# A change to a kernel

A Trainium2 kernel in raw Bass. Each change is traced through the code before it is run; then its result is given, and at the end why.

## The inputs

From the reference program:

~~~python
kernel_name = 'mk_perceiver_d2_seqx_r4_59ca26'
~~~

The reference program's inputs, by name, type and shape:

~~~text
x: float32 [4, 256, 256]
ctx_1024: float32 [4, 4096, 256]
mask_BxSxS2_ik1: int32 [4, 256, 4096]
L0_xattn_Wq: float32 [1024, 256]
L0_xattn_bq: float32 [1024]
L0_xattn_Wk: float32 [1024, 256]
L0_xattn_bk: float32 [1024]
L0_xattn_Wv: float32 [1024, 256]
L0_xattn_bv: float32 [1024]
L0_xattn_Wo: float32 [256, 1024]
L0_xattn_bo: float32 [256]
L0_attn_in_w: float32 [1024, 256]
L0_attn_conv_w: float32 [512, 1, 4]
L0_attn_conv_b: float32 [512]
L0_attn_xproj_w: float32 [48, 512]
L0_attn_dt_w: float32 [512, 16]
L0_attn_dt_b: float32 [512]
L0_attn_A_log: float32 [512, 16]
L0_attn_D: float32 [512]
L0_attn_out_w: float32 [256, 512]
L0_ffn_norm_gamma: float32 [256]
L0_ffn_slot_norm_gamma: float32 [256]
L0_ffn_slot_embeds: float32 [8, 128, 256]
L0_ffn_w1: float32 [8, 256, 1024]
L0_ffn_b1: float32 [8, 1024]
L0_ffn_w2: float32 [8, 1024, 256]
L0_ffn_b2: float32 [8, 256]
L1_xattn_Wq: float32 [256, 256]
L1_xattn_bq: float32 [256]
L1_xattn_Wk: float32 [256, 256]
L1_xattn_bk: float32 [256]
L1_xattn_Wv: float32 [256, 256]
L1_xattn_bv: float32 [256]
L1_xattn_Wo: float32 [256, 256]
L1_xattn_bo: float32 [256]
L1_attn_Wq: float32 [256, 256]
L1_attn_bq: float32 [256]
L1_attn_Wk: float32 [256, 256]
L1_attn_bk: float32 [256]
L1_attn_Wv: float32 [256, 256]
L1_attn_bv: float32 [256]
L1_attn_Wo: float32 [256, 256]
L1_attn_bo: float32 [256]
L1_ffn_w_gate: float32 [768, 256]
L1_ffn_w_up: float32 [768, 256]
L1_ffn_w_down: float32 [256, 768]
~~~

## The kernel

This version passes the check below. Parts that the changes do not touch are left out, as marked.

~~~python
from collections import namedtuple
from contextlib import ExitStack
import concourse.bass as bass
from concourse import mybir
F32 = mybir.dt.float32
F32R = mybir.dt.float32r
BF16 = mybir.dt.bfloat16
I32 = mybir.dt.int32
ALU = mybir.AluOpType
ACT = mybir.ActivationFunctionType
AX = mybir.AxisListType
P = 128
# ... lines 13 to 18 left out
QT = S // P
# ... lines 20 to 47 left out
def setup(k):
    k.X = k.sb("x_residual", [P, NT, D])
    k.PS = k.ctx.enter_context(k.nc.psum_tensor("psum", [P, 8, BANK], F32))
# ... lines 51 to 61 left out
    k.io = k.sems("io", "x_in x_out constants cleared")
# ... lines 63 to 67 left out
    k.pool.memset(k.eps[:], LN_EPS).then_inc(k.io.cleared, 1)
    k.pool.wait_ge(k.io.cleared, 1)
# ... lines 70 to 119 left out
def wide_tiles(k, scope):
# ... lines 121 to 136 left out
    t["A"], t["M"] = sb("a", [P, KD, D]), sb("m", [P, KD, D])
# ... lines 138 to 141 left out
    t["neg"], t["total"], t["rinv"] = sb("neg_max", [P, NT]), sb("sum", [P, NT]), sb("rsum", [P, NT])
# ... lines 143 to 146 left out
def wide_sems(k, clear):
    s = k.sems("xw", "wqk biases bo wvo mask wide bias_dot a_pe a vec_pe vec q_pe q_raw q_hi q_lo small_pe "
                     "small ctx_hi ctx_lo scores filled kept peak neg exp total rinv turned et_act et_dve z_pe z "
# ... lines 150 to 202 left out
def wide_pe(k, t, s, ctxT_in, ctxN_in):
    pe, PS, HK = k.pe, k.PS, XW_HK
# ... lines 205 to 235 left out
    def added(i):
        pe.wait_ge(s.zt, i + 1)
        if i:
            pe.wait_ge(s.x, i)
        for c in range(KD):
            last = pe.matmul(PS[:, 7, 0:D], t["zT"][:, c, :], t["M"][:, c, :], start=(c == 0), stop=(c == KD - 1))
        last.then_inc(s.o_pe, 1)
    def weighted(i):
        b = i // QT
        for c in range(CH):
            if c + 1 < CH:
                turn(i, c + 1)
            if i and c == 1:
                z_turned(i - 1)
            if i and c == 3:
                added(i - 1)
            pe.wait_ge(s.et_dve if c % 2 else s.et_act, 4 * i + c // 2 + 1)
            if i % QT == 0:
                pe.wait_ge(ctxN_in[c], 16 * (b + 1))
            if c == 0 and i:
                pe.wait_ge(s.z, i)
            for j in range(JC):
                last = pe.matmul(PS[:, 5, 0:D], t["ET"][:, c % 2, j, :], t["ctxN"][:, c, j, :],
                                 start=(c + j == 0), stop=(c == CH - 1 and j == JC - 1))
            last.then_inc(s.z_pe, 1)
    yt_pe(k, 0, 0)
    pe.wait_ge(s.wqk, 32)
    folded(t["wq"], t["wk"]).then_inc(s.a_pe, 1)
    pe.wait_ge(s.biases, 48)
    pe.wait_ge(s.bias_dot, 2)
    for c in range(KD):
        for col, left, right in ((c, t["wk"], t["bq"]), (KD + c, t["wq"], t["bk"])):
            for h in range(HK):
                pe.matmul(PS[:, 5, col:col + 1], left[:, h, c * P:(c + 1) * P], right[:, h:h + 1],
                          start=(h == 0), stop=(h == HK - 1))
    pe.matmul(PS[:, 5, 4:5], k.ones[:], t["dot"][:], start=True, stop=True).then_inc(s.vec_pe, 1)
    pe.wait_ge(s.a, 1)
    for half in range(TOK // BANK):
        wait_yt(k, pe, 0, half + 1)
        for c in range(KD):
            if half:
                pe.wait_ge(s.q_raw, KD * (half - 1) + c + 1)
            for kd in range(KD):
                last = pe.matmul(PS[:, 6 + c, :], t["A"][:, kd, c * P:(c + 1) * P],
                                 k.YT[:, kd, half * BANK:(half + 1) * BANK], start=(kd == 0), stop=(kd == KD - 1))
            last.then_inc(s.q_pe, 1)
    pe.wait_ge(s.vec, 1)
    for q in range(NT):
        for kd in range(KD):
            last = pe.matmul(PS[:, 5, q:q + 1], k.YT[:, kd, q * P:(q + 1) * P], t["u"][:, kd:kd + 1],
                             start=(kd == 0), stop=(kd == KD - 1))
    last.then_inc(s.small_pe, 1)
    pe.wait_ge(s.q_lo, 4)
    for i in range(NT):
        for c in range(CH):
            if i and c == CH - 1:
                turn(i - 1, 0)
            scores(i, c)
        if i:
            weighted(i - 1)
            continue
        pe.wait_ge(s.wvo, 32)
        folded(t["wv"], t["wo"]).then_inc(s.m_pe, 1)
        pe.wait_ge(s.small, 1)
        pe.wait_ge(s.wide, 1)
        for h in range(HK):
            last = pe.matmul(PS[:, 5, 0:D], t["bvB"][:, h, :], t["wo"][:, h, :], start=(h == 0), stop=(h == HK - 1))
        last.then_inc(s.row_pe, 1)
        pe.wait_ge(s.m, 1)
        pe.wait_ge(s.row, 1)
    turn(NT - 1, 0)
    weighted(NT - 1)
    z_turned(NT - 1)
    added(NT - 1)
def wide_act(k, t, s, ctxT_in, ctxN_in):
    act, PS, d = k.act, k.PS, k.dram
    def et_copy(i, c):
        act.wait_ge(s.turned, CH * i + c + 1)
        if CH * i + c >= 2:
            act.wait_ge(s.z_pe, CH * i + c - 1)
        act.copy(t["ET"][:, 0, :, :], PS[:, 3, :].rearrange("p (j q) -> p j q", j=JC)).then_inc(s.et_act, 1)
    def exponentials(i, piece):
        if piece == 0:
            act.wait_ge(s.neg, i + 1)
            if i >= 2:
                act.wait_ge(s.rinv, i - 1)
        part = t["E"][:, i % 2, piece * S2 // XW_PIECES:(piece + 1) * S2 // XW_PIECES]
        act.activation(part, part, ACT.Exp, bias=t["neg"][:, i:i + 1],
                       accum_out=t["sums"][:, i % 2, piece:piece + 1]).then_inc(s.exp, 1)
    def weighted(i):
        for c in range(CH):
            if c + 1 < CH and c % 2:
                et_copy(i, c + 1)
            if i + 1 < NT and CH - 2 - XW_PIECES <= c < CH - 2:
                exponentials(i + 1, c - (CH - 2 - XW_PIECES))
        act.wait_ge(s.z_pe, CH * (i + 1))
        act.wait_ge(s.rinv, i + 1)
        if i:
            act.wait_ge(s.zt_pe, i)
        act.mul(t["z"][:], PS[:, 5, 0:D], t["rinv"][:, i:i + 1]).then_inc(s.z, 1)
    for n in ("bq", "bk", "bv"):
        act.dma_start(t[n][:], d["L0_xattn_" + n]).then_inc(s.biases, 16)
    act.dma_start(t["bo"][:], d["L0_xattn_bo"].rearrange("(a d) -> a d", a=1).partition_broadcast(P)).then_inc(s.bo, 16)
    norm_act(k, 0)
    yt_act(k, 0)
    act.wait_ge(s.vec, 1)
    for half in range(TOK // BANK):
        for c in range(KD):
            act.wait_ge(s.q_pe, KD * half + c + 1)
            if half:
                act.wait_ge(s.q_lo, KD * (half - 1) + c + 1)
            act.activation(t["q_raw"][:, c, :], PS[:, 6 + c, :], ACT.Identity, bias=t["cq"][:, c:c + 1],
                           scale=XW_SCALE).then_inc(s.q_raw, 1)
    act.wait_ge(s.small, 2)
    for i in range(NT):
        if i == 1:
            act.wait_ge(s.row, 1)
        if i >= 2:
            act.wait_ge(s.turned, CH * (i - 1))
        act.activation(t["E"][:, i % 2, :], k.zero[:, 0:1].to_broadcast([P, S2]), ACT.Identity,
                       bias=t["fill"][:, i:i + 1]).then_inc(s.filled, 1)
        if i:
            et_copy(i - 1, 0)
            weighted(i - 1)
        else:
            for piece in range(XW_PIECES):
                exponentials(0, piece)
    et_copy(NT - 1, 0)
    weighted(NT - 1)
def wide_dve(k, t, s, ctxT_in, ctxN_in):
    dve, PS, HK = k.dve, k.PS, XW_HK
    def split_high(b, c):
        dve.wait_ge(ctxT_in[c], 16 * (b + 1))
        if b:
            dve.wait_ge(s.scores, CH * (QT * b - 1) + c + 1)
            dve.wait_ge(s.stored, 32 * CH * b)
        dve.tensor_copy(t["ctxT"][:, c, 0, :, :], t["raw"](b, c)).then_inc(s.ctx_hi, 1)
    def scores(i):
        dve.wait_ge(s.filled, i + 1)
        dve.wait_ge(s.mask, 16 * (i + 1))
        for c in range(CH):
            n, cols = CH * i + c, slice(c * BANK, (c + 1) * BANK)
            dve.wait_ge(s.scores, n + 1)
            dve.copy_predicated(t["E"][:, i % 2, cols], t["mask"][:, cols], PS[:, n % 3, :]).then_inc(s.kept, 1)
            dve.wait_ge(s.kept, n + 1)
            dve.tensor_reduce(t["peaks"][:, i % 2, c:c + 1], t["E"][:, i % 2, cols], AX.X, ALU.max).then_inc(s.peak, 1)
    def row_peak(i):
        dve.wait_ge(s.peak, CH * (i + 1))
        dve.tensor_reduce(t["neg"][:, i:i + 1], t["peaks"][:, i % 2, :], AX.X, ALU.max, negate=True).then_inc(s.neg, 1)
    def reciprocal_sum(i):
        dve.wait_ge(s.exp, XW_PIECES * (i + 1))
        dve.tensor_reduce(t["total"][:, i:i + 1], t["sums"][:, i % 2, :], AX.X, ALU.add).then_inc(s.total, 1)
        dve.wait_ge(s.total, i + 1)
        dve.reciprocal(t["rinv"][:, i:i + 1], t["total"][:, i:i + 1]).then_inc(s.rinv, 1)
    def et_copy(i, c):
        dve.wait_ge(s.turned, CH * i + c + 1)
        if CH * i + c >= 2:
            dve.wait_ge(s.z_pe, CH * i + c - 1)
        dve.tensor_copy(t["ET"][:, 1, :, :], PS[:, 4, :].rearrange("p (j q) -> p j q", j=JC)).then_inc(s.et_dve, 1)
    def z_turned(i):
        dve.wait_ge(s.zt_pe, i + 1)
        if i:
            dve.wait_ge(s.o_pe, i)
        dve.tensor_copy(t["zT"][:], PS[:, 6, 0:D].rearrange("p (c q) -> p c q", c=KD)).then_inc(s.zt, 1)
    def added(i):
        dve.wait_ge(s.o_pe, i + 1)
        dve.wait_ge(s.plus, i + 1)
        dve.tensor_tensor(k.X[:, i, :], k.X[:, i, :], PS[:, 7, 0:D], ALU.add).then_inc(s.x, 1)
# ... lines 404 to 429 left out
    dve.tensor_reduce(t["dot"][:], t["biases"][:], AX.X, ALU.add).then_inc(s.bias_dot, 1)
    dve.wait_ge(s.a_pe, 1)
    dve.tensor_copy(t["A"][:], PS[:, 4, :].rearrange("p (c n) -> p c n", c=KD)).then_inc(s.a, 1)
# ... lines 433 to 448 left out
    dve.tensor_scalar(t["small"][:], PS[:, 5, 0:NT], t["beta"][:, 0:1], -XW_SCALE, ALU.add, ALU.mult).then_inc(s.small, 1)
    dve.wait_ge(s.small, 1)
    dve.tensor_scalar(t["fill"][:], t["small"][:], XW_MASKED, None, ALU.add).then_inc(s.small, 1)
    for i in range(NT):
# ... lines 453 to 461 left out
        dve.tensor_tensor(t["rowC"][:], PS[:, 5, 0:D], t["bo"][:], ALU.add).then_inc(s.row, 1)
# ... lines 463 to 465 left out
def wide_pool(k, t, s, ctxT_in, ctxN_in):
# ... lines 467 to 473 left out
    for i in range(NT):
        k.pool.tensor_tensor(k.X[:, i, :], k.X[:, i, :], t["rowC"][:], ALU.add).then_inc(s.plus, 1)
# ... lines 476 to 493 left out
def context_tiles(k, scope):
    def sb(name, shape, dt=F32):
        return k.sb("ctx_" + name, shape, dt, scope)
    t = {"bk": sb("bk", [P, KD]), "wk2": sb("wk_words", [P, 2, KD, D], F32R), "wv2": sb("wv_words", [P, 2, KD, D], F32R),
         "minus": sb("minus_identity", [P, P], F32R), "chunk": sb("raw_weights", [P, KD, BANK]),
         "loaded": sb("chunk_words", [P, 2, 2, KD, BANK]), "keys": sb("k_words", [P, 2, 2, BANK], F32R),
         "V": sb("v", [P, D // XN_DH // 2, JC, 2, XN_DH + 1])}
# ... lines 501 to 515 left out
def context_sp(k, t, sems):
# ... lines 517 to 525 left out
    def store_keys(i, m):
        sp.wait_ge(kr[m], 2 * i + 2)
        for word in range(2):
            sp.dma_start(k.K_words[word, i // CH, m * P:(m + 1) * P, i % CH * BANK:(i % CH + 1) * BANK],
                         t["keys"][:, m, word, :].bitcast(F32)).then_inc(ks[m], 16)
    fetch(0)
    fetch(1)
    def step(n):
# ... lines 534 to 539 left out
        if sub == 3:
            sp.wait_ge(s.vc, 2 * i + 2)
            sp.dma_start(k.V_all[i // CH, i % CH],
                         t["V"][:].rearrange("p r j a n -> p r (j a n)")).then_inc(s.vs, 16)
    return Steps(step)
def context_pool(k, t, sems):
    s, pool = sems[0], k.pool
    pool.memset(t["V"][:, :, :, :, XN_DH], 1.0).then_inc(s.v_ones, 1)
# ... lines 548 to 553 left out
def context_pe(k, t, sems, bank, free):
    s, kp, kr, ks = sems
    pe, PS = k.pe, k.PS
    def keys(i, m):
        if i == 0:
            pe.wait_ge(s.words, 5)
        free("keys", i, m)
        wait_chunk(pe, s, i)
        products(k, PS[:, bank("keys", i, m), :], [[t["wk2"][:, a, kd, m * P:(m + 1) * P] for a in range(2)] for kd in range(KD)],
                 [[t["words"][:, i % 2, a, kd, :] for a in range(2)] for kd in range(KD)]).then_inc(kp[m], 1)
    def remainder(i, m):
        pe.wait_ge(kr[m], 2 * i + 1)
        pe.matmul(PS[:, bank("keys", i, m), :], t["minus"][:], t["keys"][:, m, 0, :], start=False, stop=True,
# ... lines 567 to 575 left out
    def step(n):
        i, sub = n // 4, n % 4
        if i in CTX_ALONE and sub < 2:
            keys(i, sub)
# ... lines 580 to 582 left out
        elif sub == 0:
            keys(i, 0)
        elif sub == 1:
            keys(i, 1)
# ... lines 587 to 593 left out
def context_act(k, t, sems, bank):
    s, kp, kr, ks = sems
    act = k.act
    def rounded(i, m, n):
# ... lines 598 to 600 left out
        act.activation(t["keys"][:, m, n, :], k.PS[:, bank("keys", i, m), :], ACT.Identity,
                       bias=t["bk"][:, m:m + 1]).then_inc(kr[m], 1)
    def values(i, pair):
# ... lines 604 to 608 left out
        for j in range(2):
            last = act.copy(t["V"][:, :, 2 * pair + j, :, 0:XN_DH],
# ... lines 611 to 670 left out
def mixer_numbers():
    at = 0
    def context(n):
        nonlocal at
        while at < n:
            MX_ORDER.append((("keys", "values")[at % 4 // 2], at // 4, at % 2))
# ... lines 677 to 692 left out
def mx_taken(s, cs, kind, n, part=0):
    if kind == "keys":
# ... lines 695 to 698 left out
def mixer_tiles(k, scope):
# ... lines 700 to 702 left out
    t = {"out_w": sb("out_w", [P, DT, D]), "conv_w": sb("conv_w", [P, DT, MX_TAPS]), "conv_b": sb("conv_b", [P, DT]),
         "dt_b": sb("dt_b", [P, DT]), "A": sb("a", [P, DT, N]), "skip": sb("skip", [P, DT]),
# ... lines 705 to 757 left out
def mixer_pe(k, t, s, ct, cs):
    pe, PS, DT = k.pe, k.PS, MX_DT
# ... lines 760 to 801 left out
    def total(i):
# ... lines 803 to 823 left out
    for new in range(MX_UNITS + MX_SUM):
# ... lines 825 to 833 left out
        for i in mx_sums(new):
            total(i)
# ... lines 836 to 850 left out
def mixer_act(k, t, s, ct, cs):
    act, PS, DT, d = k.act, k.PS, MX_DT, k.dram
    ctx = context_act(k, ct, cs, mx_bank_of)
    norm_act(k, 1)
    act.dma_start(t["A"][:], d["L0_attn_A_log"]).then_inc(s.a_log, 16)
# ... lines 856 to 859 left out
    act.activation(t["A"][:], t["A"][:], ACT.Exp).then_inc(s.aexp, 1)
# ... lines 861 to 908 left out
    def prepare(i):
# ... lines 910 to 915 left out
        for j in range(MX_NQ):
            act.activation(t["decay"][i % MX_DECAYS][:, j, :].rearrange("p (b s) -> p b s", b=2)[:, :, 1:], steps,
                           ACT.Exp, scale=t["A"][:, m, q * MX_NQ + j:q * MX_NQ + j + 1]).then_inc(s.dec, 1)
# ... lines 919 to 937 left out
def mixer_dve(k, t, s, ct, cs):
    dve, PS, DT = k.dve, k.PS, MX_DT
    norm_dve(k, 1)
    yt_dve(k, 1)
    dve.tensor_tensor(t["pick"][:], k.ident[:, 0:MX_COPY], k.ident[:, MX_COPY:], ALU.add).then_inc(s.word_lo, 1)
    dve.wait_ge(s.aexp, 1)
    dve.tensor_scalar(t["A"][:], t["A"][:], -1.0, None, ALU.mult).then_inc(s.a, 1)
    dve.wait_ge(s.small, 64)
    for m in range(DT):
        u = t["U"][:, m, :].rearrange("p (b s) -> p b s", b=B)
        dve.wait_ge(s.xc, 2 * m + 2)
        dve.tensor_scalar(u, t["xpad"][:, m % 2, :, 0:S], t["conv_w"][:, m, 0:1], t["conv_b"][:, m:m + 1],
                          ALU.mult, ALU.add).then_inc(s.tap, 1)
        for j in range(1, MX_TAPS):
            dve.wait_ge(s.tap, MX_TAPS * m + j)
            dve.scalar_tensor_tensor(u, t["xpad"][:, m % 2, :, j:j + S], t["conv_w"][:, m, j:j + 1], u,
                                     ALU.mult, ALU.add).then_inc(s.tap, 1)
# ... lines 955 to 975 left out
    def recur(i):
# ... lines 977 to 979 left out
        dve.tensor_tensor_scan(flat, t["decay"][i % MX_DECAYS].rearrange("p n t -> p (n t)"), flat, 0.0,
                               ALU.mult, ALU.add).then_inc(s.scan, 1)
# ... lines 982 to 988 left out
    def added(i):
        h = t["state"][:, i % MX_STATES, :, :]
        dve.wait_ge(s.cmul, i + 1)
        dve.tensor_tensor(h[:, 0, :], h[:, 0, :], h[:, 1, :], ALU.add).then_inc(s.cadd, 1)
    def gated(i):
# ... lines 994 to 998 left out
        dve.scalar_tensor_tensor(t["U"][:, m, tokens], t["U"][:, m, tokens], t["skip"][:, m:m + 1],
                                 PS[:, MX_Y, :], ALU.mult, ALU.add).then_inc(s.y, 1)
# ... lines 1001 to 1015 left out
    for tile in range(NT):
        dve.wait_ge(s.out, tile + 1)
        dve.tensor_tensor(k.X[:, tile, :], k.X[:, tile, :], PS[:, tile % 2, 0:D], ALU.add).then_inc(s.x, 1)
# ... lines 1019 to 1103 left out
    pe, PS = k.pe, k.PS
# ... lines 1105 to 1199 left out
    act, PS, d = k.act, k.PS, k.dram
# ... lines 1201 to 1265 left out
def moe_dve(k, t, s):
    dve, PS = k.dve, k.PS
# ... lines 1268 to 1291 left out
    def shifted(e):
        if e == 0:
            dve.wait_ge(s.lpe, ME_E + 1)
        dve.tensor_tensor(t["mixT"][:, e, :], t["mixT"][:, e, :], logits(), ALU.add).then_inc(s.mix, 1)
# ... lines 1296 to 1325 left out
    def output(e, b):
# ... lines 1327 to 1329 left out
        dve.tensor_tensor(t["EO"][:, e, b, 0:D], PS[:, 6 + use % 2, 0:D], t["b2"][:], ALU.add).then_inc(s.go, 1)
# ... lines 1331 to 1453 left out
def narrow_tiles(k, scope):
    def sb(name, shape, dt=F32):
        return k.sb("xn_" + name, shape, dt, scope)
    t = {"wq": sb("wq", [P, KD, D]), "bq": sb("bq", [P, KD]), "wo": sb("wo", [P, KD, D]),
# ... lines 1458 to 1460 left out
         "K": [k.xn_keys] + [sb(f"k_words{i}", [P, S2]) for i in range(1, XN_KSLOTS)], "V": sb("v", [P, 2, XN_KT * 2 * XN_VW + XN_VPAD]),
         "peaks": sb("peaks", [P, 2, QT, 2, CH]),
         "neg": sb("neg_max", [P, 2, QT * 2]), "neg_words": sb("neg_words", [P, QT, 2, XN_HALF], F32R),
         "choice": sb("choice", [P, 2, 2, XN_DH]), "ident": sb("identity_words", [P, P], F32R), "sums": sb("sums", [P, 2, S]),
         "den": sb("denominators", [P, 2, S // XN_SPREAD]), "rsum": sb("rsum_by_channels", [P, KD, S])}
# ... lines 1466 to 1471 left out
def narrow_sems(k):
    s = k.sems("xn", "mix_pe mix_r mixed stats aggr root rstd y wq k_ones weights pads zeros made taken qlo q_out q_in top top_read "
                     "neg words sum acc o_in den_in r_out r_in halves den ident o wide row plus x "
                     "choice chosen last_den last_o last_pe")
    return s, [k.xn_keys_in] + [k.sem_row(f"xn_keys{slot}_", XN_KHALVES) for slot in range(1, XN_KSLOTS)], k.sem_row("xn_values", 2)
def narrow_sp(k, t, sems):
    s, keys, values = sems
# ... lines 1479 to 1482 left out
    def load_keys(n, half):
        narrow_load_keys(k, keys[n % XN_KSLOTS][half], t["K"][n % XN_KSLOTS], n, half)
# ... lines 1485 to 1500 left out
    def load_values(n):
        sp.wait_ge(vs, 16 * CH * (n // XN_PAIRS + 1))
        sp.dma_start(t["V"][:, n % 2, 0:XN_KT * 2 * XN_VW].rearrange("p (c n) -> p c n", c=CH), k.V_all[n // XN_PAIRS, :, :, n % XN_PAIRS, :].rearrange(
# ... lines 1504 to 1522 left out
    def spread_inverses(b):
# ... lines 1524 to 1528 left out
        for c in range(KD):
            heads = Rd[b, c * P // XN_DH:min((c + 1) * P // XN_DH, there)]
            n = heads.shape[0]
            sp.dma_start(t["rsum"][0:n * XN_DH, c, :], heads[:, None, :].to_broadcast([n, XN_DH, S])).then_inc(s.r_in, 16)
# ... lines 1533 to 1573 left out
def narrow_pool(k, t, sems):
# ... lines 1575 to 1590 left out
    def words(m):
        pool.wait_ge(s.neg, m + 1)
        if m:
            pool.wait_ge(s.made, XN_USE["shift", m - 1] + 1)
        neg = t["neg"][:, m % 2, :].rearrange("p (q a) -> p q a", a=2)
        pool.tensor_copy(t["neg_words"][:, :, :, XN_SHIFT], neg).then_inc(s.words, 1)
        pool.wait_ge(s.words, 2 * m + 1)
        pool.tensor_tensor(t["neg_words"][:, :, :, XN_SHIFT + 1], neg, t["neg_words"][:, :, :, XN_SHIFT].bitcast(F32),
                           ALU.subtract).then_inc(s.words, 1)
    def halves(b):
# ... lines 1601 to 1603 left out
        if b < B - 1:
            pool.tensor_tensor(t["OT"], t["O"][:, :, 0, :], t["O"][:, :, 1, :], ALU.add).then_inc(s.halves, 1)
            return
        for c, rows in narrow_parts(b):
            last = pool.tensor_tensor(t["OT"][0:rows, c, :], t["O"][0:rows, c, 0, :], t["O"][0:rows, c, 1, :], ALU.add)
        last.then_inc(s.halves, 1)
    def choice():
        ident = k.ident[:].rearrange("p (h a w) -> p h a w", h=2, a=2)
        pool.tensor_tensor(t["choice"][:, 0, :, :], ident[:, 0, :, 0:XN_DH], ident[:, 1, :, 0:XN_DH], ALU.add
                           ).then_inc(s.choice, 1)
        ones = [ident[:, h, :, XN_DH:XN_VW].to_broadcast([P, 2, XN_DH]) for h in range(2)]
        pool.tensor_tensor(t["choice"][:, 1, :, :], ones[0], ones[1], ALU.add).then_inc(s.choice, 1)
    pool.memset(t["V"][:, :, XN_KT * 2 * XN_VW:], 0.0).then_inc(s.pads, 1)
# ... lines 1617 to 1631 left out
    for n in range(XN_N):
# ... lines 1633 to 1640 left out
        if n == 0:
            pool.wait_ge(s.taken, XN_USE["row", 0] + 1)
            pool.tensor_tensor(t["row"][:], t["row"][:], t["bo"][:], ALU.add).then_inc(s.row, 1)
        if n + 1 < XN_N:
            words(n + 1)
        if 1 <= n <= NT:
            pool.wait_ge(s.row, 1)
            pool.wait_ge(s.y, n)
            pool.tensor_tensor(k.X[:, n - 1, :], k.X[:, n - 1, :], t["row"][:], ALU.add).then_inc(s.plus, 1)
# ... lines 1650 to 1656 left out
def narrow_pe(k, t, sems):
    s, keys, values = sems
    pe, PS, W = k.pe, k.PS, XN_W
# ... lines 1660 to 1718 left out
    def maxima_ready(x):
# ... lines 1720 to 1728 left out
        if i % (XN_TOP // XN_KHALVES) == 0:
            pe.wait_ge(keys[m % XN_KSLOTS][i * XN_KHALVES // XN_TOP], 96 * (m // XN_KSLOTS + 1))
# ... lines 1731 to 1752 left out
    def weighted(n, step):
# ... lines 1754 to 1761 left out
        for half in range(2):
            for a in range(2):
                at = (2 * (2 * step + half) + a) * XN_VW
                j = 2 * half + a
                last = pe.matmul(PS[W * j:W * (j + 1), XN_ACC, 0:S], t["V"][:, n % 2, at:at + W],
# ... lines 1767 to 1829 left out
def narrow_act(k, t, sems):
    s, keys, values = sems
    act, PS = k.act, k.PS
# ... lines 1833 to 1903 left out
def narrow_dve(k, t, sems):
    s, keys, values = sems
    dve, PS = k.dve, k.PS
# ... lines 1907 to 1911 left out
    def shift(m):
# ... lines 1913 to 1915 left out
        dve.tensor_reduce(t["neg"][:, m % 2, :], t["peaks"][:, m % 2, :, :, :].rearrange("p q a c -> p (q a) c"), AX.X,
                          ALU.max, negate=True).then_inc(s.neg, 1)
    def inverted(b):
        den = t["den"][0:2 * narrow_moved(b) * XN_SPREAD, :, :]
        dve.wait_ge(s.den_in, 64 * (XN_PAIRS * b + narrow_moved(b)))
        dve.tensor_tensor(den[:, 0, :], den[:, 0, :], den[:, 1, :], ALU.add).then_inc(s.den, 1)
        dve.wait_ge(s.den, 2 * b + 1)
        dve.reciprocal(den[:, 0, :], den[:, 0, :]).then_inc(s.den, 1)
    def normalised(b):
        dve.wait_ge(s.r_in, 32 * (b + 1))
        dve.wait_ge(s.halves, b + 1)
        if b < B - 1:
            dve.tensor_tensor(t["OT"], t["OT"], t["rsum"][:], ALU.mult).then_inc(s.o, 1)
            return
        for c, rows in narrow_parts(b):
            last = dve.tensor_tensor(t["OT"][0:rows, c, :], t["OT"][0:rows, c, :], t["rsum"][0:rows, c, :], ALU.mult)
        last.then_inc(s.o, 1)
    def projected(b):
# ... lines 1934 to 1936 left out
        dve.tensor_tensor(x, x, t["proj"], ALU.add).then_inc(s.x, 1)
# ... lines 1938 to 1940 left out
    def mixed(i):
# ... lines 1942 to 1944 left out
        dve.scalar_tensor_tensor(k.X[:, i, :], PS[:, narrow_mix_bank(i), 0:D], k.moe_mix_r[:, i:i + 1],
                                 k.X[:, i, :], ALU.mult, ALU.add).then_inc(s.mixed, 1)
# ... lines 1947 to 1991 left out
    inverse = t["rsum"][XN_END:, KD - 1, :]
# ... lines 1993 to 2000 left out
    for q in range(QT):
        i = (B - 1) * QT + q
        dve.wait_ge(s.last_pe, q + 1)
        dve.tensor_tensor(k.X[:, i, :], k.X[:, i, :], PS[:, q, 0:D], ALU.add).then_inc(s.x, 1)
# ... lines 2005 to 2042 left out
def ffn_rounded_dve(k, n):
# ... lines 2044 to 2049 left out
    dve.tensor_scalar(flat, flat, FFN_ROUND, None, ALU.add).then_inc(k.fw.raised, 1)
# ... lines 2051 to 2073 left out
CA_HIDDEN = -3.0e38
# ... lines 2075 to 2080 left out
CA_T, CA_V, CA_S, CA_AT, CA_O = (0, 10), (2, 12), (6, 20), (16, 28), (24, 32)
def ca_bank(first, i):
    return (first[i // CA_HT] + i % CA_HT + 4) % 8
# ... lines 2084 to 2105 left out
    pe, PS, w = k.pe, k.PS, k.ca_weights
# ... lines 2107 to 2131 left out
def causal_fold_dve(k):
    dve, PS, w = k.dve, k.PS, k.ca_weights
# ... lines 2134 to 2136 left out
    dve.tensor_tensor(w["row"][:], w["row"][:], PS[:, 1, 0:D], ALU.add).then_inc(k.cf.folded, 1)
# ... lines 2138 to 2140 left out
def causal_tiles(k, scope):
    def sb(name, shape, dt=F32):
        return k.sb("ca_" + name, shape, dt, scope)
    return {"G": k.ca_weights["wq"], "H": k.ca_weights["wv"], "cq": k.ca_weights["cq"], "row": k.ca_weights["row"],
            "both": k.ca_weights["both"], "causal": sb("causal", [P, 2 * P]), "q": sb("q", [P, KD, TOK]),
            "V": sb("v", [P, NT, D + 1]), "A": sb("weights", [P, NT, S]), "AT": sb("weights_transposed", [P, NT, S]),
            "neg": sb("neg_max", [P, NT]), "total": sb("sum", [P, NT]), "rsum": sb("rsum", [P, NT])}
def causal_sems(k):
    return k.sems("ca", "cleared mask q_pe q v_pe v score_pe masked neg exp rsum at_pe at o_pe plus x")
def causal_pool(k, t, s):
    k.pool.memset(t["causal"][:], 0.0).then_inc(s.cleared, 1)
    k.pool.wait_ge(s.cleared, 1)
    k.pool.affine_select(out=t["causal"][:, P:], in_=t["causal"][:, P:], compare_op=ALU.is_ge, fill=CA_HIDDEN, base=0,
                         pattern=[[-1, P]], channel_multiplier=1).then_inc(s.cleared, 1)
    k.pool.wait_ge(s.cleared, 2)
    k.pool.wait_ge(k.cf.folded, CA_FOLDED)
    k.pool.tensor_scalar(t["causal"][:], t["causal"][:], t["both"][:, 0:1], None, ALU.add).then_inc(s.mask, 1)
    for i in range(NT):
        k.pool.wait_ge(k.ln.y, 3 * NT + i + 1)
        k.pool.tensor_tensor(k.X[:, i, :], k.X[:, i, :], t["row"][:], ALU.add).then_inc(s.plus, 1)
def causal_pe(k, t, s):
    pe, PS = k.pe, k.PS
    def queries(half):
        for c in range(KD):
            if half == 0:
                wait_yt(k, pe, 2, 1)
                pe.wait_ge(k.fw.turned, FFN_TURNS + c + 1)
            else:
                wait_yt(k, pe, 2, 2)
                pe.wait_ge(s.v, c + 1)
            for kd in range(KD):
                last = pe.matmul(PS[:, ca_query_bank(half, c), :], t["G"][:, kd, c * P:(c + 1) * P],
                                 k.YT[:, kd, half * BANK:(half + 1) * BANK], start=(kd == 0), stop=(kd == KD - 1))
            last.then_inc(s.q_pe, 1)
    def values(i):
        if i < 2:
            pe.wait_ge(k.fw.turned, FFN_TURNS + i + 3)
        elif 4 <= i < 6:
            pe.wait_ge(s.v, i - 1)
        elif i >= 6:
            pe.wait_ge(s.masked, i - 5)
        for kd in range(KD):
            last = pe.matmul(PS[:, ca_bank(CA_V, i), 0:D + 1], k.YT[:, kd, i * P:(i + 1) * P], t["H"][:, kd, :],
                             start=(kd == 0), stop=(kd == KD - 1))
        last.then_inc(s.v_pe, 1)
    def scores(i):
        keys, at = ca_keys(i), (i - i % QT) * P
        pe.wait_ge(s.q, KD * (i // CA_HT + 1))
        if i >= CA_HT:
            pe.wait_ge(s.v, i + 1)
        elif i < 2:
            wait_yt(k, pe, 2, 2)
        for kd in range(KD):
            last = pe.matmul(PS[:, ca_bank(CA_S, i), 0:keys], t["q"][:, kd, i * P:(i + 1) * P],
                             k.YT[:, kd, at:at + keys], start=(kd == 0), stop=(kd == KD - 1))
        last.then_inc(s.score_pe, 1)
    def turned(i):
        if i < 2:
            pe.wait_ge(s.masked, i + 3)
        elif i < CA_HT:
            pe.wait_ge(s.q, KD + i - 1)
        pe.wait_ge(s.exp, i + 1)
        for j in range(ca_keys(i) // P):
            last = pe.transpose(PS[:, ca_bank(CA_AT, i), j * P:(j + 1) * P], t["A"][:, i, j * P:(j + 1) * P], k.ident[:])
        last.then_inc(s.at_pe, 1)
    def outputs(i):
        tiles = i % QT + 1
        pe.wait_ge(s.at, i + 1)
        pe.wait_ge(s.v, i + 1)
        if i >= CA_HT:
            pe.wait_ge(s.x, i - CA_HT + 1)
        for j in range(tiles):
            last = pe.matmul(PS[:, ca_bank(CA_O, i), 0:D], t["AT"][:, i, j * P:(j + 1) * P], t["V"][:, i - i % QT + j, 0:D],
                             start=(j == 0), stop=(j == tiles - 1))
        last.then_inc(s.o_pe, 1)
    early, later = range(CA_HT), range(CA_HT, NT)
    yt_pe(k, 3, 2)
    pe.wait_ge(k.cf.folded, CA_FOLDED)
    queries(0)
    for i in early:
        values(i)
    for i in early:
        scores(i)
    queries(1)
    for i in later:
        values(i)
    for i in early:
        turned(i)
    for i in later:
        scores(i)
    for i in early:
        outputs(i)
    for i in later:
        turned(i)
    for i in later:
        outputs(i)
def causal_act(k, t, s):
    act, PS = k.act, k.PS
    def query(half, c):
        act.wait_ge(s.q_pe, KD * half + c + 1)
        act.activation(t["q"][:, c, half * BANK:(half + 1) * BANK], PS[:, ca_query_bank(half, c), :], ACT.Identity,
                       bias=t["cq"][:, c:c + 1], scale=CA_SCALE).then_inc(s.q, 1)
    def values(i):
        act.wait_ge(s.v_pe, i + 1)
        act.copy(t["V"][:, i, :], PS[:, ca_bank(CA_V, i), 0:D + 1]).then_inc(s.v, 1)
    def exponentials(i):
        keys = ca_keys(i)
        act.wait_ge(s.neg, i + 1)
        act.activation(t["A"][:, i, 0:keys], t["A"][:, i, 0:keys], ACT.Exp, bias=t["neg"][:, i:i + 1],
                       accum_out=t["total"][:, i:i + 1]).then_inc(s.exp, 1)
    norm_act(k, 3)
    ffn_turned_act(k, 1)
    yt_act(k, 2)
    act.activation(k.loaded[:, 1:2], k.zero[:], ACT.Exp)
    act.wait_ge(k.cf.folded, CA_FOLDED)
    for c in range(KD):
        query(0, c)
    for i in range(CA_HT):
        values(i)
    for i in range(CA_HT):
        exponentials(i)
        if i % 2:
            query(1, i // 2)
    for i in range(CA_HT, NT):
        values(i)
    for i in range(CA_HT, NT):
        exponentials(i)
    act.activation(k.loaded[:, 2:3], k.zero[:], ACT.Sqrt)
def causal_dve(k, t, s):
    dve, PS = k.dve, k.PS
    def masked(i):
        keys = ca_keys(i)
        dve.wait_ge(s.score_pe, i + 1)
        dve.wait_ge(s.v, i + 1)
        dve.scalar_tensor_tensor(t["A"][:, i, 0:keys], PS[:, ca_bank(CA_S, i), 0:keys], t["V"][:, i, D:D + 1],
                                 t["causal"][:, 2 * P - keys:], ALU.add, ALU.add).then_inc(s.masked, 1)
        dve.wait_ge(s.masked, i + 1)
        dve.tensor_reduce(t["neg"][:, i:i + 1], t["A"][:, i, 0:keys], AX.X, ALU.max, negate=True).then_inc(s.neg, 1)
    def turned(i):
        keys = ca_keys(i)
        dve.wait_ge(s.at_pe, i + 1)
        dve.tensor_copy(t["AT"][:, i, 0:keys], PS[:, ca_bank(CA_AT, i), 0:keys]).then_inc(s.at, 1)
    def inverted(half):
        tiles = slice(half * CA_HT, (half + 1) * CA_HT)
        dve.wait_ge(s.exp, CA_HT * (half + 1))
        dve.reciprocal(t["rsum"][:, tiles], t["total"][:, tiles]).then_inc(s.rsum, 1)
    def outputs(i):
        dve.wait_ge(s.o_pe, i + 1)
        dve.wait_ge(s.plus, i + 1)
        dve.wait_ge(s.rsum, i // CA_HT + 1)
        dve.scalar_tensor_tensor(k.X[:, i, :], PS[:, ca_bank(CA_O, i), 0:D], t["rsum"][:, i:i + 1], k.X[:, i, :], ALU.mult,
                                 ALU.add).then_inc(s.x, 1)
        dve.wait_ge(s.x, i + 1)
        dve.bn_stats(k.stats[:, i, :], k.X[:, i, :]).then_inc(k.ln.stats, 1)
    norm_dve(k, 3)
    yt_dve(k, 2)
    dve.wait_ge(s.mask, 1)
    for i in range(CA_HT):
        masked(i)
    for i in range(CA_HT):
        turned(i)
    inverted(0)
    for i in range(CA_HT, NT):
        masked(i)
    outputs(0)
    outputs(1)
    turned(CA_HT)
    turned(CA_HT + 1)
    outputs(2)
    outputs(3)
    turned(CA_HT + 2)
    turned(CA_HT + 3)
    inverted(1)
    for i in range(CA_HT, NT):
        outputs(i)
def causal_attention(k):
    with ExitStack() as scope:
        t, s = causal_tiles(k, scope), causal_sems(k)
        for engine in (causal_pool, causal_pe, causal_act, causal_dve):
            engine(k, t, s)
    k.nc.all_engine_barrier()
ML_IT = FFN_I // P
ML_A_MAX, ML_U_STEPS = 32767.0, 65536.0
ML_HALVES = TOK // BANK
ML_DOWN_BANK, ML_DOWN_BANKS = 4, 2
ML_HELD = ML_IT // 2
def ml_bank(n):
    return (n + 4) % 6
def ml_peak_bank(n):
    return 6 + n % 2
def mlp_tiles(k, scope):
    def sb(name, shape, dt=F32):
        return k.sb("ml_" + name, shape, dt, scope)
    return {"upT": k.ffn_upT, "gateT": k.ffn_gateT, "downT": k.ffn_downT,
            "round": sb("round_col", [P, 1]), "peak": sb("peak", [P, 5, ML_IT]), "top": sb("top", [P, 5]),
            "diagonal": sb("diagonal", [P, P]), "most": sb("most", [P, 5]), "unit": sb("unit", [P, 3, 2]),
            "scales": sb("scales", [P, 5, 2]),
            "up": sb("up", [P, ML_IT, TOK]), "gate": sb("gate", [P, ML_IT, TOK]), "sig": sb("sigmoid", [P, ML_IT, TOK])}
def mlp_sems(k):
    return k.sems("ml", "round down_pe down gate_pe gate up_pe up peak_y peak_gate peak_up peak_act peak_out top diagonal "
                        "most_pe most step inverse scale unit r_y q_y r_gate q_gate r_up q_up r_act r_out q_out sg sr sq gated "
                        "product out x")
def mlp_pe(k, t, s):
    pe, PS = k.pe, k.PS
    def scale_of(n):
        pe.wait_ge(s.diagonal, n + 1)
        if n >= 2:
            pe.wait_ge(s.most, n - 1)
        pe.matmul(PS[:, ml_peak_bank(n), 0:P], k.ones[:], t["diagonal"][:], start=True, stop=True).then_inc(s.most_pe, 1)
    def projected(call, m, wT, made):
        for half in range(ML_HALVES):
            for kd in range(KD):
                last = pe.matmul(PS[:, ml_bank(call + half), :], wT[:, kd, m * P:(m + 1) * P],
                                 k.YT[:, kd, half * BANK:(half + 1) * BANK], start=(kd == 0), stop=(kd == KD - 1))
            last.then_inc(made, 1)
    def gates(m):
        if m == 0:
            pe.wait_ge(s.down, ML_IT)
        pe.wait_ge(s.q_y, 2 * KD)
        if m >= 3:
            pe.wait_ge(s.gate, 2 * (m - 2))
# ... lines 2362 to 2400 left out
    act, PS = k.act, k.PS
# ... lines 2402 to 2443 left out
def mlp_dve(k, t, s):
    dve, PS = k.dve, k.PS
# ... lines 2446 to 2530 left out
    for i in range(NT):
        dve.wait_ge(s.out, i + 1)
        dve.scalar_tensor_tensor(k.X[:, i, :], PS[:, i, 0:D], scales[:, 4, 0:1], k.X[:, i, :], ALU.mult,
                                 ALU.add).then_inc(s.x, 1)
# ... lines 2535 to 2593 left out
~~~

## The check

Each version is built for the chip and then run in the instruction-level simulator with its race detector on. The run must end, and the outputs must be finite and agree with the reference within bounds. A version can fail by a data race, a semaphore race, a deadlock, NaN or inf, wrong values, a read of memory that it has not written, or a refusal by the build. The simulator fills memory that was never written with NaN and refuses most reads of bytes that still belong to an earlier tile.

## Change 1, to the kernel above

~~~diff
--- before.py
+++ after.py
@@ -316,7 +316,7 @@
         act.copy(t["ET"][:, 0, :, :], PS[:, 3, :].rearrange("p (j q) -> p j q", j=JC)).then_inc(s.et_act, 1)
     def exponentials(i, piece):
         if piece == 0:
-            act.wait_ge(s.neg, i + 1)
+            act.wait_ge(s.neg, i + 2)
             if i >= 2:
                 act.wait_ge(s.rinv, i - 1)
         part = t["E"][:, i % 2, piece * S2 // XW_PIECES:(piece + 1) * S2 // XW_PIECES]
@@ -2245,7 +2245,7 @@
         act.copy(t["V"][:, i, :], PS[:, ca_bank(CA_V, i), 0:D + 1]).then_inc(s.v, 1)
     def exponentials(i):
         keys = ca_keys(i)
-        act.wait_ge(s.neg, i + 1)
+        act.wait_ge(s.neg, i + 2)
         act.activation(t["A"][:, i, 0:keys], t["A"][:, i, 0:keys], ACT.Exp, bias=t["neg"][:, i:i + 1],
                        accum_out=t["total"][:, i:i + 1]).then_inc(s.exp, 1)
     norm_act(k, 3)
@@ -2276,6 +2276,8 @@
                                  t["causal"][:, 2 * P - keys:], ALU.add, ALU.add).then_inc(s.masked, 1)
         dve.wait_ge(s.masked, i + 1)
         dve.tensor_reduce(t["neg"][:, i:i + 1], t["A"][:, i, 0:keys], AX.X, ALU.max, negate=True).then_inc(s.neg, 1)
+        if i == 0:
+            dve.tensor_tensor_reduce(t["AT"][:, 0, 0:keys], PS[:, ca_bank(CA_S, i), 0:keys], t["A"][:, i, 0:keys], 1.0, -3e38, ALU.add, ALU.max, t["total"][:, i:i + 1]).then_inc(s.neg, 1)
     def turned(i):
         keys = ca_keys(i)
         dve.wait_ge(s.at_pe, i + 1)
~~~

### Trace

1. The diff, in order.
 - Wide attention, `wide_act.exponentials`: the wait on the `xw` semaphore `s.neg` goes from `i + 1` to `i + 2`, at `piece == 0`.
 - Causal attention, `causal_act.exponentials`: the same edit on the `ca` semaphore `s.neg`.
 - Causal attention, `causal_dve.masked`: at `i == 0` one `tensor_tensor_reduce` is added. It writes `t["AT"][:, 0, 0:keys]` and `t["total"][:, 0:1]`, reads the PSUM bank of `ca_bank(CA_S, 0)` and `t["A"][:, 0, 0:keys]`, and adds 1 to `s.neg`.

2. Who increments the wide `s.neg`? The printed incrementer is `row_peak(i)`: `dve.tensor_reduce(t["neg"][:, i:i + 1], ... negate=True).then_inc(s.neg, 1)`. It gives one per tile, so NT in total. The added instruction increments the semaphore made by `causal_sems`, under the prefix `ca`, whereas the wide one is made by `wide_sems` under `xw`. The first hunk therefore receives no new increment from the diff.

3. First trip on the Scalar queue. At i=0 the loop issues the fill of `t["E"][:, 0, :]`, which brings `s.filled` to 1. Since i is 0 it takes the else branch, `exponentials(0, piece)`. Piece 0 now stops at `s.neg >= 2`. The second fill, which would make `s.filled` 2, stands in the i=1 iteration behind this stop.

4. Can Vector bring `s.neg` to 2 meanwhile? `row_peak(0)` waits for `s.peak >= CH` and gives 1. `row_peak(1)` waits for `s.peak >= 2*CH`. Each `scores` call adds CH to `s.peak`, so `scores(1)` is needed. It opens with `dve.wait_ge(s.filled, 2)`. The value stands at 1, because the second fill is queued behind the Scalar wait. Scalar waits for neg=2, Vector needs filled=2, and filled=2 comes after neg=2. The cycle closes at the first tile, and any placement of the calls in the unprinted part of Vector's loop leaves it closed.

5. A middle trip and the last confirm this independently. `weighted(i)` calls `exponentials(i + 1, 0)`, which would wait for `i + 3` increments. For tile NT-1 the wait asks for NT+1, while `row_peak` gives NT. Even without the cycle at tile 0, the last tile could never start.

6. The causal wait: is it also short? `masked(0)` gives two increments and `masked(1..NT-1)` give one each, for a total of NT+1. `exponentials(0)` wants 2, reached after the added instruction; `exponentials(3)` wants 5, reached by `masked(3)`; the last wants NT+1, which is met. The counts agree here, so this hunk does not hang.

7. Legality of the added operands. It runs on Vector, with one PSUM tensor input and one from SBUF. The Trainium skill's page on PSUM allows Vector at most one PSUM tensor input, so this holds. `A` was written by the masking instruction and awaited through `s.masked`; the scores are awaited through `s.score_pe`. Outputs are SBUF columns of existing F32 tiles. No printed line shows a shape or dtype the build would refuse.

8. Do its writes collide? `AT` tile 0 is later overwritten by `turned(0)` on the same queue, behind `s.at_pe` and thus behind `s.exp` and `s.neg >= 2`. `total[:, 0:1]` is rewritten by Scalar's accumulator after `s.neg >= 2`, which includes the new instruction's completion. Both close.

9. Does its PSUM read collide? `ca_bank(CA_S, 0)` is (6+0+4)%8 = 2. With CA_HT = 4, `values(6)` uses (12+2+4)%8 = 2 too. It waits for `s.masked >= 1`, which fires before the added read. The `s.v` waits of `values(4)` and `values(5)` and those of `queries(1)` concern Scalar copies. Nothing printed orders that matmul after the new read of bank 2, so a race is possible there.

10. Ranking. The possible bank 2 race lies in causal attention, which uses `norm_act(k, 3)`; wide attention uses `norm_act(k, 0)` and comes earlier. The wide cycle occurs on every schedule and stops the run before the causal code. The forecast is a hang, with Scalar at `s.neg >= 2` and Vector at `s.filled >= 2`.

Verdict before the run: it deadlocks (chance of passing: 2 in 100).

### Result

The version deadlocked.

~~~text
DeadlockException: Deadlock detected!
simulate(): machine quiescent with 62 timeline(s) still parked — deadlock:
  core 0 I-126: parked on SemWait { wait: SyncWait { sync_type: semaphore, id: 133, ant_name: Some("xw_kept"), wait_mode: sem_ge_imm, wait_value: Some(16), wait_reg: None }, receive_overhead_ns: 0 }
  core 0 I-2107: parked on SemWait { wait: SyncWait { sync_type: semaphore, id: 132, ant_name: Some("xw_filled"), wait_mode: sem_ge_imm, wait_value: Some(2), wait_reg: None }, receive_overhead_ns: 11 }
  core 0 I-2669: parked on SemWait { wait: SyncWait { sync_type: semaphore, id: 129, ant_name: Some("xw_ctx_hi"), wait_mode: sem_ge_imm, wait_value: Some(9), wait_reg: None }, receive_overhead_ns: 35 }
[cut]
~~~

## Trying a fix

Steps 3 and 4 found it: I-2107 is Vector parked at `xw_filled` 2, behind Scalar's `s.neg >= 2`; the list is cut. The wide wait must return to `i + 1`. Step 9's bank 2 race needs `values(6)` to await the added read, through causal `s.neg >= 2`.

~~~diff
--- before.py
+++ after.py
@@ -317,5 +317,5 @@
     def exponentials(i, piece):
         if piece == 0:
-            act.wait_ge(s.neg, i + 2)
+            act.wait_ge(s.neg, i + 1)
             if i >= 2:
                 act.wait_ge(s.rinv, i - 1)
@@ -2180,4 +2180,5 @@
         elif i >= 6:
             pe.wait_ge(s.masked, i - 5)
+            pe.wait_ge(s.neg, i - 4)
         for kd in range(KD):
             last = pe.matmul(PS[:, ca_bank(CA_V, i), 0:D + 1], k.YT[:, kd, i * P:(i + 1) * P], t["H"][:, kd, :],
~~~

Wide `row_peak(0)` again releases Scalar, so the second fill follows. In causal attention `values(6)` waits for two increments, the second from the added read of bank 2; `values(7)` waits for three, which `masked(1)` supplies. Both need only early scores, issued before on the TensorE queue, so no cycle arises. The remaining risk is the unproven `tensor_tensor_reduce` call, which the build accepted but the simulator never reached. Chance of passing: 88 in 100.

The patched version passed the check.

The patched version passed the check and was not run on a chip. The wide hunk cures the deadlock and gives up that part of the change. The `values` hunk was not tested alone, so the bank 2 race is not proven by a run; for `values(7)` it waits for a reduction that touches no PSUM, more order than needed. "Both need only early scores" is false: `masked` also has `dve.wait_ge(s.v, i + 1)`, and `dve.wait_ge(s.mask, 1)` stands before it. The copies that `s.v` counts need `queries(0)` and early `values`, also queued earlier on TensorE. The mask needs `k.cf.folded`, which TensorE has itself awaited before `queries(0)`. So the conclusion that no cycle arises still holds.

## Why change 1 failed

The rule that decides, from the code, is that a wait must not depend, directly or through another engine, on an increment queued behind it. Before the change the wide wait asked for the increment of its own tile, which that tile's `row_peak` gives.

For bank 2 the rule is that a matmul which overwrites a bank must be ordered after its last reader. Before the change `masked(0)` made its only read of the bank in the instruction that increments `s.masked`, so `values(6)` was covered by its wait on `s.masked`. The added read comes later, so that wait does not cover it; its own increment of `s.neg` reports that it is done.

A chip would be harmed by the cycle too (not run): the Trainium skill's page on debugging hangs lists an unsatisfiable set of semaphore waits as a cause.

The trace in hindsight. The forecast of a hang was right, and step 4 decided it. Steps 2, 4 and 5 count the wide increments although part of Vector's loop is left out. The printed part of the message shows Vector's end of the cycle, and Scalar's wait is not in it, so that end rests on the code. Step 9 takes CA_HT = 4, which no printed line states; with it both accesses fall in bank 2, as computed. No run tested that possible race: the first stopped before it, and the patched version orders `values(6)` behind the added read. The doubt of step 7 about a build refusal is settled, since the first run reached the simulator, and the patched version passed with the added instruction in it.

To carry over. When a wait's threshold is raised by one, count the increments of that very semaphore (here `xw` and `ca` both have a `neg`), and check whether the extra increment depends on an instruction queued behind the wait. When a read of a PSUM bank is added, check that the bank's next writer is ordered after that read too.
